# A change to a kernel

A Trainium2 kernel in raw Bass. Each change is traced through the code before it is run; then its result is given, and at the end why.

## The inputs

From the reference program:

~~~python
kernel_name = 'mk_xattn_ffn_d1_seqx_r8_b8fdf1'
~~~

The reference program's inputs, by name, type and shape:

~~~text
x: float32 [64, 64, 128]
ctx_1024: float32 [64, 64, 128]
L0_xattn_Wq: float32 [128, 128]
L0_xattn_bq: float32 [128]
L0_xattn_Wkv: float32 [256, 128]
L0_xattn_bkv: float32 [256]
L0_xattn_q_gamma: float32 [8]
L0_xattn_k_gamma: float32 [8]
L0_ffn_w1: float32 [128, 512]
L0_ffn_b1: float32 [512]
L0_ffn_w2: float32 [512, 128]
L0_ffn_b2: float32 [128]
~~~

## The kernel

This version passes the check below. Parts that the changes do not touch are left out, as marked.

~~~python
from contextlib import ExitStack
import numpy as np
import concourse.bass as bass
from concourse import mybir
F32 = mybir.dt.float32
F16 = mybir.dt.float16
I32 = mybir.dt.int32
ALU = mybir.AluOpType
ACT = mybir.ActivationFunctionType
AX = mybir.AxisListType
P = 128
BATCH, SEQ, DIM = 64, 64, 128
TOKENS = BATCH * SEQ
HEADS, DH = 16, 8
FF = 512
TILES = TOKENS // P
STEPS = TILES // 2
PAIRS = HEADS // 2
# ... lines 19 to 22 left out
VW = 16
GT = 4
GROUPS = TILES // GT
GTOK = GT * P
CH = FF // P
UNITS = 2
UW = CH // UNITS * GTOK
# ... lines 30 to 33 left out
FIX = 256.0
ROUND = 12582912.0
SEG = 64
def xattn_ffn(nc, x_d, ctx_d, wq_d, bq_d, wkv_d, bkv_d, gq_d, gk_d, w1_d, b1_d, w2_d, b2_d, out_d):
# ... lines 38 to 42 left out
    def runs(n, count):
        return not isinstance(n, int) or 0 <= n < count
    ctx = ExitStack()
    with ctx:
        def sb(name, shape, dt=F32):
            return ctx.enter_context(nc.sbuf_tensor(name, shape, dt))
        def ps(name, shape, dt=F32):
            return ctx.enter_context(nc.psum_tensor(name, shape, dt))
        ident = sb("ident", [P, P])
        ident16 = sb("ident16", [P, P], F16)
        ones16 = sb("ones16", [P, P], F16)
# ... lines 54 to 57 left out
        round_out = sb("round_out", [P, 1])
        gelu_lo = sb("gelu_lo", [P, 1])
        gelu_hi = sb("gelu_hi", [P, 1])
# ... lines 61 to 66 stand in the diff
        bv_rep = sb("bv_rep", [P, 4, 2, DH])
        gq_rep = sb("gq_rep", [P, DH])
        gk_rep = sb("gk_rep", [P, DH])
# ... lines 70 to 76 stand in the diff
        b_mid = sb("b_mid", [3, B_END], F16)
        b_pick = sb("b_pick", [3, B_END])
        b_parts = sb("b_parts", [P, B_END], F16)
        x_all = sb("x_all", [P, TOKENS])
        c_in = [sb(f"c_in{k}", [P, 2, DIM]) for k in range(2)]
# ... lines 82 to 91 left out
        xcT = sb("xcT", [P, 2, 2, P])
        qk_sq = sb("qk_sq", [P, 2, 2, DIM])
        ms = sb("ms", [P, 4 * HEADS])
        ms_ln = sb("ms_ln", [P, 4 * HEADS])
        rms_inv = sb("rms_inv", [P, 4 * HEADS])
        qk_hat = sb("qk_hat", [P, 2, 2, DIM])
        parts = sb("parts", [P, 2 * K_BASE + 32], F16)
        def side(which):
            return parts[:, K_BASE * which:K_BASE * which + SIDE].rearrange("p (t r) -> p t r", t=2)
        def slot(which, n):
            return parts[:, K_BASE * which:K_BASE * which + SIDE].rearrange("p (g s d) -> p g s d", s=4, d=DH)[:, :, n, :]
        def both(offset, stride):
            return parts[:, offset:offset + 2 * stride].rearrange("p (w r) -> p w r", w=2)[:, :, 0:SIDE].rearrange(
                "p w (g s d) -> p w g s d", s=4, d=DH)
        high_slots = both(0, K_BASE + DH)[:, :, :, 0:2, :]
# ... lines 107 to 113 stand in the diff
        gqk_sq = sb("gqk_sq", [P, DH])
        bound_sq = sb("bound_sq", [P, 1])
        minus_max = sb("minus_max", [P, TILES * HEADS], F16)
        row_max = sb("row_max", [P, 4, KT])
        x_guard = sb("x_guard", [P, DIM])
        c_guard = sb("c_guard", [P, DIM])
        xn_guard = sb("xn_guard", [P, 1, DIM])
        x2T = [sb(f"x2T{k}", [P, GTOK]) for k in range(2)]
        hz = [sb(f"hz{u}", [P, UW]) for u in range(UNITS)]
        seg0 = [sb(f"seg0{u}", [P, UW]) for u in range(UNITS)]
        frac = [sb(f"frac{u}", [P, UW], I32) for u in range(UNITS)]
# ... lines 125 to 146 stand in the diff
        S = {n: ctx.enter_context(nc.semaphore(n)) for n in names}
        def wait(eng, name, value):
            if not isinstance(value, int) or value > 0:
                eng.wait_ge(S[name], value)
        def wait_alone(eng, name, value):
            wait(eng, name, value)
            if not isinstance(value, int):
# ... lines 154 to 156 left out
        def guarded(eng, tile_stages):
            eng.wait_ge(S["bound_sq_ready"], 1)
            bits = eng.value_load(bound_sq[0:1, 0:1].bitcast(I32))
            with eng.If(bits > SAFE_BITS):
                with eng.Fori(0, TILES) as t:
                    tile_stages(t)
# ... lines 163 to 169 stand in the diff
                wait(sp, "x_loaded", s * 16)
                sp.dma_start(x_all[:, bass.ds(s * 2 * P, 2 * P)].rearrange("p (t d) -> p t d", t=2),
                             x_tok[:, bass.ds(s * 2, 2), :]).then_inc(S["x_loaded"], 16)
            def load_c(s, par):
                wait(sp, "c_loaded", s * 16)
                wait(sp, "c_free", s * 16 if not isinstance(s, int) or s > 1 else 0)
                sp.dma_start(c_in[par][:], c_tok[:, bass.ds(s * 2, 2), :]).then_inc(S["c_loaded"], 16)
            load_x(0)
            for gg in range(2):
                for half in range(2):
                    at = B_Q + 64 * gg + 32 * half
                    sp.dma_start(b_rows[:, at:at + 32].rearrange("p (i d) -> p i d", d=DH),
                                 bq_d[64 * gg:64 * gg + 64].rearrange("(i f d) -> f i d", f=2, d=DH)[half].unsqueeze(0).to_broadcast([3, 4, DH])).then_inc(S["small_loaded"], 16)
# ... lines 183 to 208 left out
            with sp.Fori(0, GROUPS) as g:
                sp.wait_ge(S["y_ready"], g + 1)
                sp.dma_start(out_tok[:, bass.ds(g * GT, GT), :],
                             x_all[:, bass.ds(g * GTOK, GTOK)].rearrange("p (t d) -> p t d", t=GT)).then_inc(S["y_stored"], 16)
            sp.wait_ge(S["y_stored"], 16 * GROUPS)
        @block.gpsimd
        def _(pool):
# ... lines 216 to 223 left out
            def layer_norm(out, x, mean, spread, times, n, sems, count):
                var_done, rstd_done, centred, done = (S[name] for name in sems)
                g.tensor_scalar(var_eps[:, 0:n], spread, times, LN_EPS, ALU.mult, ALU.add).then_inc(var_done, 1)
                g.tensor_tensor(out, x.rearrange("p (t d) -> p t d", t=n), mean.to_broadcast([P, n, DIM]), ALU.subtract).then_inc(centred, 1)
# ... lines 228 to 231 left out
                g.tensor_tensor(out, out, rstd[:, 0:n].unsqueeze(2).to_broadcast([P, n, DIM]), ALU.mult).then_inc(done, 1)
            def norm_x(s):
                wait(pool, "ln_stats", s + 1)
                wait_alone(pool, "in_t", s)
                layer_norm(xn[:], x_all[:, bass.ds(s * 2 * P, 2 * P)], stats[:, :, 1:2], stats[:, :, 2], 1.0 / DIM, 2,
                           ("ln_var", "ln_rstd", "xn_centred", "xn_ready"), s + 1)
            def rstd_x2(s):
                wait(pool, "ln2_stats", s + 1)
                wait_alone(pool, "xn2_ready", 2 * s)
# ... lines 241 to 251 stand in the diff
                g.tensor_tensor(low_slot, qk_hat[:].rearrange("p w t (h d) -> p w (t h) d", d=DH), high_slots[:, :, :, 0, :],
                                ALU.subtract).then_inc(S["lo_ready"], 1)
# ... lines 254 to 257 left out
            def step(s):
                if runs(s + 2, STEPS):
                    norm_x(s + 2)
# ... lines 261 to 267 stand in the diff
            g.tensor_copy(ident16[:], ident[:]).then_inc(S["consts_ready"], 1)
            g.memset(ones16[:], 1.0).then_inc(S["consts_ready"], 1)
            step(-2)
            g.memset(parts[:], 0.0).then_inc(S["parts_zeroed"], 1)
            pool.wait_ge(S["parts_zeroed"], 1)
            g.memset(slot(1, 3)[:, :, 0], 1.0).then_inc(S["parts_zeroed"], 1)
            pool.wait_ge(S["v_zeroed"], 2)
            for k in range(2):
                for half in range(2):
# ... lines 277 to 282 stand in the diff
                layer_norm(xn_guard[:], x_guard[:], moments[:, :, 0:1], moments[:, :, 1], 1.0, 1, ("g_var", "g_rstd", "g_centred", "g_xn"), t + 1)
            guarded(pool, guard)
            for s in range(-1, LOOP_FROM):
                step(s)
            with pool.Fori(LOOP_FROM // 2, LOOP_TO // 2) as j:
                step(2 * j)
                step(2 * j + 1)
            for s in range(LOOP_TO, STEPS - 1):
                step(s)
            def f_interpolate(gr, u):
                n = UNITS * gr + u
                wait(pool, "slope_done", n + 1)
                if gr + 1 < GROUPS:
                    wait(pool, "frac_ready", n + UNITS + 1)
                g.tensor_tensor(y_raw[u][:], g_lo[n % 3][:], y_raw[u][:], ALU.add).then_inc(S[f"gelu{u}_done"], 1)
# ... lines 298 to 306 left out
        def _(act):
            a = nc.scalar
            for dst, src in ((wq_raw[:], wq_d), (wkv_raw[:], wkv_v)):
                act.dma_start(dst, src).then_inc(S["wqkv_loaded"], 16)
            a.preload_act_table_set("natural_log_exp_and_others")
# ... lines 312 to 322 stand in the diff
                wait(act, "ms_logged", s + 1)
                wait(act, "qk_normed", s)
                a.activation(rms_inv[:], ms_ln[:], ACT.Exp, scale=-0.5).then_inc(S["rms_ready"], 1)
            def copy_parts(s):
                wait(act, "parts_t", 2 * s + 1)
                wait(act, "scores_ready", 4 * s)
                a.activation(partsT[0][:].rearrange("p q k n -> p (q k n)"), bank_qkT, ACT.Copy).then_inc(S["parts_t_copied0"], 1)
            def copy_outT(s):
                wait(act, "pv_done", s + 1)
                wait(act, "out_back", s)
                a.activation(outT[:].rearrange("p t g n -> p (t g n)"), bank_o[:], ACT.Copy).then_inc(S["outT_copied"], 1)
            def exps(s, i):
                wait(act, "scores_ready", 4 * s + i + 1)
                wait(act, "pv_done", s)
                a.activation(probs[i][:].rearrange("p t g n -> p (t g n)"), bank_s(i), ACT.Exp).then_inc(S["probs_ready"], 1)
            def step(s):
                if runs(s + 1, STEPS):
                    square(s + 1)
                if runs(s, STEPS):
                    copy_parts(s)
                if runs(s + 1, STEPS):
                    rms(s + 1)
                if runs(s - 1, STEPS):
                    copy_outT(s - 1)
                if runs(s + 2, STEPS):
                    copy_in(s + 2)
                if runs(s, STEPS):
                    for i in range(4):
                        exps(s, i)
            act.wait_ge(S["setup_dve"], 5)
            def guard(t):
# ... lines 354 to 360 stand in the diff
                a.activation(rms_inv[:, 0:2 * HEADS], ms_ln[:, 0:2 * HEADS], ACT.Exp, scale=-0.5).then_inc(S["g_rms"], 1)
                act.wait_ge(S["g_parts_t"], t + 1)
                a.activation(partsT[0][:].rearrange("p q k n -> p (q k n)"), bank_qkT, ACT.Copy).then_inc(S["g_parts_copied"], 1)
            guarded(act, guard)
            for s in range(-2, LOOP_FROM):
                step(s)
            with act.Fori(LOOP_FROM // 2, LOOP_TO // 2) as j:
                step(2 * j)
                step(2 * j + 1)
            for s in range(LOOP_TO, STEPS - 2):
                step(s)
# ... lines 372 to 378 stand in the diff
                wait(act, "frac_ready", n - 1)
                a.activation(hz[u][:], banks_s[u][:], ACT.Identity, bias=round_c[:]).then_inc(S["hz_ready"], 1)
            def gelu_low(gr, u):
# ... lines 382 to 385 left out
                a.activation(g_lo[n % 3][:], seg0[u][:], ACT.Gelu, bias=gelu_lo[:], scale=1.0 / FIX).then_inc(S["glo_ready"], 1)
            def gelu_high(gr, u):
                n = UNITS * gr + u
                wait(act, "slope_done", n)
# ... lines 390 to 396 stand in the diff
            def unit(stage, n):
                if n < UNITS * GROUPS:
                    stage(n // UNITS, n % UNITS)
            def group(gr):
# ... lines 401 to 408 left out
                unit(round_hidden, n + 4)
                if gr + 3 < GROUPS:
# ... lines 411 to 417 stand in the diff
            copy_parts(last)
            copy_x2(0)
# ... lines 420 to 425 left out
            a.preload_act_table(ACT.Gelu)
# ... lines 427 to 437 left out
        def _(dve):
            v = nc.vector
            for dst, value in ((rms_eps, RMS_EPS), (round_c, ROUND), (round_out, ROUND / FIX),
                               (gelu_lo, -ROUND / FIX), (gelu_hi, (SEG - ROUND) / FIX)):
                v.memset(dst[:], value).then_inc(S["setup_dve"], 1)
            v.memset(b_parts[:], 0.0).then_inc(S["b_zeroed"], 1)
            for k in range(2):
                v.memset(v_blk[k][:, :, :, :, :].rearrange("p b q h e -> p (b q h e)"), 0.0).then_inc(S["v_zeroed"], 1)
# ... lines 446 to 456 left out
            def norm_x2(s):
                wait(dve, "ln2_rstd", s + 1)
                for t in range(2):
                    v.tensor_scalar(xn2_all[:, tok(s, t, 2)], x_all[:, tok(s, t, 2)], stats2[:, t, 1:2], rstd2[:, t:t + 1],
                                    ALU.subtract, ALU.mult).then_inc(S["xn2_ready"], 1)
            def mean_square(s):
                wait(dve, "qk_squared", s + 1)
                wait(dve, "ms_logged", s)
                v.tensor_reduce(ms[:], qk_sq[:].rearrange("p w t (h d) -> p (w t h) d", d=DH), AX.X, ALU.add).then_inc(S["ms_ready"], 1)
            def normalise(s):
                wait(dve, "rms_ready", s + 1)
                wait(dve, "lo_ready", s)
                wait(dve, "hi_ready", s)
                v.tensor_tensor(qk_hat[:].rearrange("p w t (h d) -> p (w t h) d", d=DH),
                                bank_qk.rearrange("p (e d) -> p e d", d=DH),
                                rms_inv[:].unsqueeze(2).to_broadcast([P, 4 * HEADS, DH]), ALU.mult).then_inc(S["qk_normed"], 1)
# ... lines 473 to 479 stand in the diff
                v.tensor_copy(slot(0, 3)[:, :, 0].rearrange("p (t k i) -> p t k i", t=2, i=4),
                              minus_max[:, bass.ds(s * 2 * HEADS, 2 * HEADS)].rearrange("p (t i k) -> p t k i", t=2, i=4)).then_inc(S["shift_ready"], 1)
            def copy_parts(s):
                wait(dve, "parts_t", 2 * s + 2)
                wait(dve, "scores_ready", 4 * s)
# ... lines 485 to 491 stand in the diff
                                    bank_in[rows, 0:4 * 64].rearrange("p (b q d) -> p b q d", b=4, d=DH),
                                    bv_rep[rows, :, :, :].rearrange("p i g d -> p (i g) d").unsqueeze(1).to_broadcast([64, 4, PAIRS, DH]),
                                    ALU.add).then_inc(S["v_evac"], 1)
            def heads_out(s):
                wait(dve, "out_back", s + 1)
                wait(dve, "x1_ready", s)
                o = bank_o[:].rearrange("p (c e) -> p c e", e=VW)
                v.reciprocal(den_inv[:], o[:, :, DH]).then_inc(S["den_ready"], 1)
                wait(dve, "den_ready", s + 1)
                v.tensor_tensor(attn[:].rearrange("p (c d) -> p c d", d=DH), o[:, :, 0:DH],
                                den_inv[:].unsqueeze(2).to_broadcast([P, 2 * HEADS, DH]), ALU.mult).then_inc(S["attn_ready"], 1)
            def step(s, par):
                if runs(s + 1, STEPS):
                    mean_square(s + 1)
# ... lines 506 to 516 stand in the diff
                if runs(s - 2, STEPS):
                    norm_x2(s - 2)
                if runs(s + 3, STEPS):
                    ln_statistics(s + 3)
            step(-3, 1)
# ... lines 522 to 528 stand in the diff
                    v.tensor_copy(wkT[:, 8 * gg + 4 * half:8 * gg + 4 * half + 4, :], kvT[:, half::2, :, 0]).then_inc(S["w_ready"], 1)
                    v.tensor_copy(wvT[:, half, :, gg, :], kvT[:, half::2, :, 1]).then_inc(S["w_ready"], 1)
            done = 5
            def setup(instruction, then=True):
                nonlocal done
                instruction.then_inc(S["setup_dve"], 1)
                done += 1
                if then:
                    dve.wait_ge(S["setup_dve"], done)
            def bias_parts(cols, stage, ready):
                if stage == 0:
                    setup(v.tensor_copy(b_hi[:, cols], b_rows[:, cols]))
                    setup(v.tensor_tensor(b_rest[:, cols], b_rows[:, cols], b_hi[:, cols], ALU.subtract))
                elif stage == 1:
                    setup(v.tensor_copy(b_mid[:, cols], b_rest[:, cols]))
                    setup(v.tensor_tensor(b_rest[:, cols], b_rest[:, cols], b_mid[:, cols], ALU.subtract))
                elif stage == 2:
                    setup(v.tensor_scalar(b_pick[:, cols], b_hi[:, cols], ident[0:3, 0:1], None, ALU.mult))
                    setup(v.scalar_tensor_tensor(b_pick[:, cols], b_mid[:, cols], ident[0:3, 1:2], b_pick[:, cols], ALU.mult, ALU.add))
                else:
                    v.scalar_tensor_tensor(b_parts[0:3, cols], b_rest[:, cols], ident[0:3, 2:3], b_pick[:, cols],
                                           ALU.mult, ALU.add).then_inc(S[ready], 1)
            dve.wait_ge(S["small_loaded"], 16 * 7)
            dve.wait_ge(S["identity_ready"], 1)
            dve.wait_ge(S["b_zeroed"], 1)
            kv = bkv_rep[:].rearrange("p (h d e) -> p h d e", d=DH, e=2)
# ... lines 555 to 560 stand in the diff
                for half in range(2):
                    at = B_K + 64 * gg + 32 * half
                    setup(v.tensor_copy(b_rows[:, at:at + 32].rearrange("p (i d) -> p i d", d=DH), kv[0:3, 8 * gg + half:8 * gg + 8:2, :, 0]),
                          then=(gg == 1 and half == 1))
            for stage in range(4):
                bias_parts(slice(B_Q, B_1), stage, "bqk_ready")
            for half in range(2):
                rows = slice(64 * half, 64 * half + 64)
                for gg in range(2):
                    setup(v.tensor_copy(bv_rep[rows, :, gg, :], kv[rows, 8 * gg + half:8 * gg + 8:2, :, 1]), then=(half == 1 and gg == 1))
            def guard(t):
# ... lines 572 to 575 left out
                dve.wait_ge(S["g_squared"], t + 1)
                v.tensor_reduce(ms[:, 0:2 * HEADS], qk_sq[:, 0, :, :].rearrange("p q (h d) -> p (q h) d", d=DH), AX.X, ALU.add).then_inc(S["g_ms"], 1)
                dve.wait_ge(S["g_rms"], t + 1)
                hat = qk_hat[:, 0, :, :].rearrange("p t (h d) -> p (t h) d", d=DH)
# ... lines 580 to 588 stand in the diff
                for j in range(2):
                    v.tensor_reduce(row_max[:, 2 * j:2 * j + 2, :],
                                    banks_s[j][:].rearrange("p (i k n) -> p i k n", i=2, n=64)[:, :, 0:KT, :],
                                    AX.X, ALU.max).then_inc(S["g_max"], 1)
                dve.wait_ge(S["g_max"], 2 * t + 2)
                v.tensor_scalar(minus_max[:, bass.ds(t * HEADS, HEADS)], row_max[:].rearrange("p i k -> p (i k)"),
                                -1.0, LOWEST_SHIFT, ALU.mult, ALU.max).then_inc(S["g_done"], 1)
            dve.wait_ge(S["xn_ready"], 1)
            dve.wait_ge(S["parts_zeroed"], 2)
            guarded(dve, guard)
            def ffn_weights():
# ... lines 600 to 619 stand in the diff
                wait(dve, "ghi_ready", n - 1)
                wait(dve, "glo_ready", n - 1)
                v.tensor_scalar(seg0[u][:].bitcast(I32), hz[u][:].bitcast(I32), -SEG, None, ALU.bitwise_and).then_inc(S["seg_ready"], 1)
            def f_fraction(gr, u):
                n = UNITS * gr + u
                wait(dve, "slope_done", n - 1)
                v.tensor_scalar(frac[u][:], hz[u][:].bitcast(I32), SEG - 1, None, ALU.bitwise_and).then_inc(S["frac_ready"], 1)
            def f_rise(gr, u):
# ... lines 628 to 640 stand in the diff
                v.tensor_scalar(act_q[u][:].rearrange("p c n -> p (c n)"), y_raw[u][:], ROUND / FIX, ROUND / FIX, ALU.add, ALU.subtract).then_inc(S[f"actq{u}_ready"], 1)
            def f_out(gr):
                wait(dve, "ffr_ready", gr + 1)
                xs = x_all[:, gr * GTOK:(gr + 1) * GTOK]
                v.scalar_tensor_tensor(xs, bank_o[:], ROUND / FIX, xs, ALU.subtract, ALU.add).then_inc(S["y_ready"], 1)
# ... lines 646 to 674 left out
            dve.wait_ge(S["slope_done"], UNITS * GROUPS)
            v.tensor_tensor(y_raw[1][:], g_lo[(UNITS * GROUPS - 1) % 3][:], y_raw[1][:], ALU.add).then_inc(S["gelu1_done"], 1)
# ... lines 677 to 679 left out
        def _(pe):
            t_ = nc.tensor
            pe.wait_ge(S["wqkv_loaded"], 16 * 2)
            pe.wait_ge(S["identity_ready"], 1)
            t_.transpose(bank_qk[:, 0:DIM], wq_raw[:], ident[:])
            for c in range(2):
                last = t_.transpose(bank_qk[:, DIM * (c + 1):DIM * (c + 2)], wkv_raw[:, c, :], ident[:])
            last.then_inc(S["w_transposed"], 1)
            def bias(bank, b0, width, times):
                t_.matmul(bank.rearrange("p (t d) -> p t d", t=times), ones16[:],
                          b_parts[:, b0:b0 + width].unsqueeze(1).to_broadcast([P, times, width]), start=True, stop=False)
# ... lines 691 to 696 stand in the diff
                wait(pe, "xn_ready", s + 1)
                for t in range(2):
                    last = t_.transpose(bank_in[:, P * t:P * t + P], xn[:, t, :], ident[:])
                last.then_inc(S["in_t"], 1)
            def project_qk(s):
                if isinstance(s, int) and s == 0:
# ... lines 703 to 717 stand in the diff
                        last = t_.matmul(bank_in[64 * half:64 * half + 64, 64 * b:64 * b + 64],
                                         xcT[:, 1, b // 2, 64 * (b % 2):64 * (b % 2) + 64], w, start=True, stop=True)
                last.then_inc(S["v_proj"], 1)
            def transpose_parts(s, t):
                if t == 0:
                    wait(pe, "hi_ready", s + 1)
                    wait(pe, "shift_ready", s + 1)
                    wait(pe, "lo_ready", s + 1)
                if t == 0:
                    wait(pe, "parts_t_copied1", s)
                else:
                    wait(pe, "parts_t_copied0", s + 1)
                for which in range(2):
                    rows = side(which)[:, t, :]
                    for k in range(KT):
                        c0 = (which * KT + k) * P
                        last = t_.transpose(bank_qkT[:, c0:c0 + P], rows[:, P * k:P * k + P], ident16[:])
                last.then_inc(S["parts_t"], 1)
            def scores(s, t):
                wait(pe, ("parts_t_copied0", "parts_t_copied1")[t], s + 1)
                for i in range(4):
# ... lines 739 to 741 left out
                    for k in range(KT):
                        half, gg = k % 2, k // 2
# ... lines 744 to 750 left out
            def times_v(s, t, par):
                if t == 0:
                    wait(pe, "probs_ready", 4 * s + 4)
                    wait(pe, "v_evac", 2 * s + 2)
                    wait(pe, "attn_ready", s)
                for gg in range(2):
                    for b in range(2):
                        for i in range(4):
                            c0 = (2 * t + gg) * P + 64 * b
                            last = t_.matmul(bank_o[ROWS * i:ROWS * i + ROWS, c0:c0 + 64],
                                             v_blk[par][:, 2 * t + b, 2 * i + gg, :, :].rearrange("p h e -> p (h e)"),
                                             probs[i][:, t, gg, 64 * b:64 * b + 64],
                                             start=True, stop=True, tile_position=(0, ROWS * i))
                if t == 1:
                    last.then_inc(S["pv_done"], 1)
            def out_back(s):
                wait(pe, "outT_copied", s + 1)
                for a in range(4):
# ... lines 769 to 802 stand in the diff
                for which in range(2):
                    rows = side(which)[:, 0, :]
                    for k in range(KT):
                        c0 = (which * KT + k) * P
                        last = t_.transpose(bank_qkT[:, c0:c0 + P], rows[:, P * k:P * k + P], ident16[:])
                last.then_inc(S["g_parts_t"], 1)
                pe.wait_ge(S["g_parts_copied"], t + 1)
                for i in range(4):
                    rg = slice(ROWS * i, ROWS * i + ROWS)
                    for k in range(KT):
                        for b in range(2):
                            cols = slice(64 * b, 64 * b + 64)
                            last = t_.matmul(bank_s(i)[cols, 64 * k:64 * k + 64], partsT[0][rg, 0, k, cols], partsT[0][rg, 1, k, cols],
                                             start=True, stop=True, tile_position=(ROWS * i, 64 * b))
                last.then_inc(S["g_scores"], 1)
            guarded(pe, guard)
# ... lines 819 to 831 stand in the diff
                for t in range(GT):
                    last = t_.transpose(bank_in[:, P * t:P * t + P], xn2_all[:, (GT * gr + t) * P:(GT * gr + t + 1) * P], ident[:])
                last.then_inc(S["x2_t"], 1)
            ones_row = ones16[:, 0:1].to_broadcast([P, GTOK])
            def hidden(gr, u):
                n = UNITS * gr + u
                wait(pe, "x2_t_copied", gr + 1)
                wait(pe, "hz_ready", n - 1)
                for c in range(CH // UNITS):
                    f0 = P * (CH // UNITS * u + c)
                    out = banks_s[u][:, GTOK * c:GTOK * (c + 1)]
                    t_.matmul(out, b_parts[:, B_1 + f0:B_1 + f0 + P], ones_row[:], start=True, stop=False)
                    last = t_.matmul(out, w1[:, f0:f0 + P], x2T[gr % 2][:], start=False, stop=True)
                last.then_inc(S["h_proj"], 1)
            def down(gr, u):
# ... lines 847 to 853 left out
                for t in range(GT):
                    out = bank_o[:, DIM * t:DIM * t + DIM]
                    for c in range(CH // UNITS):
                        last = t_.matmul(out, act_q[u][:, c, P * t:P * t + P], w2[:, CH // UNITS * u + c, :],
                                         start=False, stop=(u == UNITS - 1 and t == GT - 1 and c == CH // UNITS - 1))
                last.then_inc(S[("actq0_used", "ff_proj")[u]], 1)
            def group(gr):
# ... lines 861 to 865 left out
                    transpose_x2(gr + 3)
                down(gr, 0)
# ... lines 868 to 883 stand in the diff
            hidden_first(0)
            scores(last_step, 0)
            scores(last_step, 1)
# ... lines 887 to 893 stand in the diff
            transpose_x2(1)
            out_back(last_step)
# ... lines 896 to 903 left out
_OUTS = [((BATCH, SEQ, DIM), 'float32')]
# ... lines 905 to 921 left out
~~~

## The check

Each version is built for the chip and then run in the instruction-level simulator with its race detector on. The run must end, and the outputs must be finite and agree with the reference within bounds. A version can fail by a data race, a semaphore race, a deadlock, NaN or inf, wrong values, a read of memory that it has not written, or a refusal by the build. The simulator fills memory that was never written with NaN and refuses most reads of bytes that still belong to an earlier tile.

## Change 1, to the kernel above

~~~diff
--- before.py
+++ after.py
@@ -61,6 +61,7 @@
         wq_raw = sb("wq_raw", [P, DIM])
         wkv_raw = sb("wkv_raw", [P, 2, DIM])
         wqT = sb("wqT", [P, DIM])
+        wqgT = sb("wqgT", [P, DIM])
         wkT = sb("wkT", [P, HEADS, DH])
         wvT = sb("wvT", [P, 2, 4, 2, DH])
         bkv_rep = sb("bkv_rep", [P, 2 * DIM])
@@ -70,7 +71,7 @@
         gqk = sb("gqk", [P, DH])
         w1 = sb("w1", [P, FF])
         w2 = sb("w2", [P, CH, DIM])
-        B_Q, B_K, B_1, B_2, B_END = 0, DIM, 2 * DIM, 2 * DIM + FF, 3 * DIM + FF
+        B_Q, B_QG, B_K, B_1, B_2, B_END = 0, DIM, 2 * DIM, 3 * DIM, 3 * DIM + FF, 4 * DIM + FF
         b_rows = sb("b_rows", [3, B_END])
         b_rest = sb("b_rest", [3, B_END])
         b_hi = sb("b_hi", [3, B_END], F16)
@@ -107,7 +108,7 @@
         low_slot = both(2 * DH, K_BASE - 2 * DH)[:, :, :, 0, :]
         partsT = [sb(f"partsT{t}", [P, 2, KT, P], F16) for t in range(2)]
         probs = [sb(f"probs{i}", [P, 2, 2, P]) for i in range(4)]
-        v_blk = [sb(f"v_blk{k}", [P, 4, PAIRS, 2, VW]) for k in range(2)]
+        v_blk = [sb(f"v_blk{k}", [P, 4, PAIRS, 2, VW]) for k in range(4)]
         outT = sb("outT", [P, 2, 2, P])
         den_inv = sb("den_inv", [P, 2 * HEADS])
         attn = sb("attn", [P, 2 * DIM])
@@ -125,22 +126,23 @@
         g_lo = [sb(f"g_lo{k}", [P, UW]) for k in range(3)]
         y_raw = [sb(f"y_raw{u}", [P, UW]) for u in range(UNITS)]
         act_q = [sb(f"act_q{u}", [P, UW // GTOK, GTOK]) for u in range(UNITS)]
-        bank_in = ps("bank_in", [P, 512])
-        g_hi = ps("g_hi", [P, UW])
-        bank_qk = g_hi[:, 0:512]
-        bank_qkT = g_hi[:, 512:1024].bitcast(F16)
+        banks_p = ps("banks_p", [P, 1536])
+        bank_in = banks_p[:, 0:512]
+        g_hi = banks_p[:, 512:1536]
+        bank_qk = banks_p[:, 512:1024]
+        bank_qkT = banks_p[:, 1024:1536].bitcast(F16)
         bank_o = ps("bank_o", [P, 512])
         banks_s = [ps(f"banks_s{t}", [P, 1024]) for t in range(2)]
         def bank_s(i):
             return banks_s[i // 2][:, 512 * (i % 2):512 * (i % 2 + 1)]
         names = """wqkv_loaded small_loaded ffw_loaded identity_set identity_ready consts_set consts_ready
-            b_zeroed v_zeroed parts_zeroed blocks_set w_transposed w_ready setup_dve gqk_ready bqk_ready ffn_ready
+            b_zeroed v_zeroed parts_zeroed blocks_set w_transposed wq_ready w_ready setup_dve gqk_ready bqk_ready ffn_ready
             x_loaded c_loaded c_free ln_stats ln_var ln_rstd xn_centred xn_ready
-            in_t in_t_copied qk_proj qk_squared ms_ready ms_logged rms_ready qk_normed q_scaled
+            in_t in_t_copied qk_proj qk_squared ms_ready ms_logged rms_ready qk_normed
             hi_ready shift_ready lo_ready parts_t parts_t_copied0 parts_t_copied1 scores_ready probs_ready v_proj v_evac
             pv_done outT_copied out_back den_ready attn_ready x1_ready
             bound_sq_ready g_done g_loaded g_stats g_moments g_var g_rstd g_centred g_xn g_in_t g_in_copied
-            g_qk g_squared g_ms g_logged g_rms g_normed g_scaled g_high g_parts_t g_parts_copied g_scores g_max
+            g_qk g_squared g_ms g_logged g_rms g_normed  g_high g_parts_t g_parts_copied g_scores g_max
             ln2_stats ln2_var ln2_rstd xn2_ready x2_t x2_t_copied h_first hz_first h_proj hz_ready
             seg_ready frac_ready glo_ready ghi_ready rise_ready slope_done gelu0_done gelu1_done actq0_ready actq1_ready
             actq0_used ff_proj ffr_ready y_ready y_stored""".split()
@@ -163,7 +165,7 @@
                 eng.wait_ge(S["g_done"], TILES + 1)
         def tok(step_or_group, tile, tiles_per):
             return bass.ds((step_or_group * tiles_per + tile) * P, P)
-        LOOP_FROM, LOOP_TO = 2, STEPS - 4
+        LOOP_FROM, LOOP_TO = 4, STEPS - 4
         @block.sync
         def _(sp):
             def load_x(s):
@@ -241,11 +243,6 @@
                 g.tensor_scalar(var_eps2[:], stats2[:, :, 2], 1.0 / DIM, LN_EPS, ALU.mult, ALU.add).then_inc(S["ln2_var"], 1)
                 pool.wait_ge(S["ln2_var"], s + 1)
                 g.tensor_tensor(rstd2[:], var_eps2[:], minus_half[:], ALU.pow).then_inc(S["ln2_rstd"], 1)
-            def scale_q(s):
-                wait(pool, "qk_normed", s + 1)
-                q = qk_hat[:, 0, :, :].rearrange("p t (h d) -> p (t h) d", d=DH)
-                g.tensor_tensor(q, q, gqk[:, :].unsqueeze(1).to_broadcast([P, 2 * HEADS, DH]),
-                                ALU.mult).then_inc(S["q_scaled"], 1)
             def lows(s):
                 wait(pool, "hi_ready", s + 1)
                 wait(pool, "parts_t", 2 * s)
@@ -261,7 +258,6 @@
                 if runs(s - 2, STEPS):
                     rstd_x2(s - 2)
                 if runs(s + 1, STEPS):
-                    scale_q(s + 1)
                     lows(s + 1)
                 if runs(s - 1, STEPS):
                     residual(s - 1)
@@ -277,6 +273,14 @@
                     wait(pool, "blocks_set", 2 * k + half)
                     g.memset(v_blk[k][64 * half:64 * half + 64, :, :, half, DH:DH + 1].rearrange("p b q e -> p b (q e)"), 1.0).then_inc(S["blocks_set"], 1)
             pool.wait_ge(S["blocks_set"], 4)
+            for k in range(2, 4):
+                g.memset(v_blk[k][:, :, :, :, :].rearrange("p b q h e -> p (b q h e)"), 0.0).then_inc(S["v_zeroed"], 1)
+            pool.wait_ge(S["v_zeroed"], 4)
+            for k in range(2, 4):
+                for half in range(2):
+                    wait(pool, "blocks_set", 2 * k + half)
+                    g.memset(v_blk[k][64 * half:64 * half + 64, :, :, half, DH:DH + 1].rearrange("p b q e -> p b (q e)"), 1.0).then_inc(S["blocks_set"], 1)
+            pool.wait_ge(S["blocks_set"], 8)
             pool.wait_ge(S["gqk_ready"], 1)
             def guard(t):
                 wait_alone(pool, "g_moments", t + 1)
@@ -312,11 +316,12 @@
             def copy_in(s):
                 wait(act, "in_t", s + 1)
                 wait(act, "v_proj", s)
-                a.activation(xcT[:].rearrange("p a t n -> p (a t n)"), bank_in[:], ACT.Copy).then_inc(S["in_t_copied"], 1)
+                a.activation(xcT[:].rearrange("p a t n -> p (a t n)"), bank_in, ACT.Copy).then_inc(S["in_t_copied"], 1)
             def square(s):
                 wait(act, "qk_proj", s + 1)
                 wait(act, "ms_ready", s)
-                a.activation(qk_sq[:].rearrange("p t q d -> p (t q d)"), bank_qk, ACT.Square).then_inc(S["qk_squared"], 1)
+                a.activation(qk_sq[:].rearrange("p w t d -> p w (t d)"),
+                             banks_p[:, 256:1280].rearrange("p (w r) -> p w r", w=2)[:, :, 0:2 * DIM], ACT.Square).then_inc(S["qk_squared"], 1)
             def rms(s):
                 wait(act, "ms_ready", s + 1)
                 a.activation(ms_ln[:], ms[:], ACT.Ln, bias=rms_eps[:], scale=1.0 / DH).then_inc(S["ms_logged"], 1)
@@ -354,7 +359,8 @@
                 act.wait_ge(S["g_in_t"], t + 1)
                 a.activation(xcT[:, :, 0, :], bank_in[:, 0:2 * P].rearrange("p (a n) -> p a n", a=2), ACT.Copy).then_inc(S["g_in_copied"], 1)
                 act.wait_ge(S["g_qk"], t + 1)
-                a.activation(qk_sq[:, 0, :, :].rearrange("p q d -> p (q d)"), bank_qk[:, 0:2 * DIM], ACT.Square).then_inc(S["g_squared"], 1)
+                a.activation(qk_sq[:, 0, :, :],
+                             banks_p[:, 256:1024].rearrange("p (w r) -> p w r", w=2)[:, :, 0:DIM], ACT.Square).then_inc(S["g_squared"], 1)
                 act.wait_ge(S["g_ms"], t + 1)
                 a.activation(ms_ln[:, 0:2 * HEADS], ms[:, 0:2 * HEADS], ACT.Ln, bias=rms_eps[:], scale=1.0 / DH).then_inc(S["g_logged"], 1)
                 act.wait_ge(S["g_logged"], t + 1)
@@ -372,7 +378,7 @@
             def copy_x2(gr):
                 wait(act, "x2_t", gr + 1)
                 wait(act, "h_proj", UNITS * (gr - 1))
-                a.activation(x2T[gr % 2][:], bank_in[:], ACT.Copy).then_inc(S["x2_t_copied"], 1)
+                a.activation(x2T[gr % 2][:], bank_in, ACT.Copy).then_inc(S["x2_t_copied"], 1)
             def round_hidden(gr, u):
                 n = UNITS * gr + u
                 wait(act, "h_proj", n + 1)
@@ -390,7 +396,7 @@
                 if n == 0:
                     act.wait_ge(S["hz_first"], 1)
                     act.wait_ge(S["parts_t_copied1"], STEPS)
-                a.activation(g_hi[:], seg0[u][:], ACT.Gelu, bias=gelu_hi[:], scale=1.0 / FIX).then_inc(S["ghi_ready"], 1)
+                a.activation(g_hi, seg0[u][:], ACT.Gelu, bias=gelu_hi[:], scale=1.0 / FIX).then_inc(S["ghi_ready"], 1)
             def round_out_ff(gr):
                 wait(act, "ff_proj", gr + 1)
                 a.activation(bank_o[:], bank_o[:], ACT.Identity, bias=round_out[:]).then_inc(S["ffr_ready"], 1)
@@ -411,7 +417,7 @@
                     copy_x2(gr + 3)
             def round_first(c):
                 act.wait_ge(S[("h_first", "h_proj")[c]], 1)
-                a.activation(hz[0][:, GTOK * c:GTOK * (c + 1)], (bank_qk, bank_in[:])[c], ACT.Identity,
+                a.activation(hz[0][:, GTOK * c:GTOK * (c + 1)], (bank_qk, bank_in)[c], ACT.Identity,
                              bias=round_c[:]).then_inc(S[("hz_first", "hz_ready")[c]], 1)
             last = STEPS - 1
             step(last - 1)
@@ -473,7 +479,7 @@
             def highs(s):
                 if isinstance(s, int) and s == 0:
                     dve.wait_ge(S["parts_zeroed"], 2)
-                wait(dve, "q_scaled", s + 1)
+                wait(dve, "qk_normed", s + 1)
                 wait(dve, "parts_t", 2 * s)
                 hat = qk_hat[:].rearrange("p w t (h d) -> p w (t h) d", d=DH)
                 v.tensor_copy(high_slots, hat.unsqueeze(3).to_broadcast([P, 2, 2 * HEADS, 2, DH])).then_inc(S["hi_ready"], 1)
@@ -485,7 +491,9 @@
                 v.tensor_copy(partsT[1][:].rearrange("p q k n -> p (q k n)"), bank_qkT).then_inc(S["parts_t_copied1"], 1)
             def bias_v(s, par):
                 wait(dve, "v_proj", s + 1)
-                wait(dve, "pv_done", s - 1)
+                wait(dve, "pv_done", s - 3)
+                if isinstance(s, int) and s == 2:
+                    dve.wait_ge(S["blocks_set"], 8)
                 for half in range(2):
                     rows = slice(64 * half, 64 * half + 64)
                     v.tensor_tensor(v_blk[par][rows, :, :, half, 0:DH],
@@ -506,11 +514,11 @@
                 if runs(s - 2, STEPS):
                     ln2_statistics(s - 2)
                 if runs(s + 1, STEPS):
-                    bias_v(s + 1, 1 - par)
-                    normalise(s + 1)
+                    bias_v(s + 1, (par + 1) % 4)
                 if runs(s, STEPS):
                     copy_parts(s)
                 if runs(s + 1, STEPS):
+                    normalise(s + 1)
                     highs(s + 1)
                 if runs(s - 1, STEPS):
                     heads_out(s - 1)
@@ -522,7 +530,7 @@
             dve.wait_ge(S["w_transposed"], 1)
             for gg in range(2):
                 v.tensor_copy(wqT[:].rearrange("p (g f i d) -> p g i f d", g=2, f=2, d=DH)[:, gg],
-                              bank_qk[:, 64 * gg:64 * gg + 64].rearrange("p (i f d) -> p i f d", f=2, d=DH)).then_inc(S["w_ready"], 1)
+                              bank_qk[:, 64 * gg:64 * gg + 64].rearrange("p (i f d) -> p i f d", f=2, d=DH)).then_inc(S["wq_ready"], 1)
             for gg in range(2):
                 kvT = bank_qk[:, DIM + DIM * gg:2 * DIM + DIM * gg].rearrange("p (h d e) -> p h d e", d=DH, e=2)
                 for half in range(2):
@@ -555,6 +563,11 @@
             setup(v.tensor_tensor(gqk[:], gq_rep[:], gk_rep[:], ALU.mult))
             v.tensor_scalar(gqk[:], gqk[:], float(DH) ** -0.5, None, ALU.mult).then_inc(S["gqk_ready"], 1)
             dve.wait_ge(S["gqk_ready"], 1)
+            dve.wait_ge(S["wq_ready"], 2)
+            v.tensor_tensor(wqgT[:].rearrange("p (h d) -> p h d", d=DH), wqT[:].rearrange("p (h d) -> p h d", d=DH),
+                            gqk[:].unsqueeze(1).to_broadcast([P, HEADS, DH]), ALU.mult).then_inc(S["w_ready"], 1)
+            setup(v.tensor_tensor(b_rows[:, B_QG:B_K].rearrange("p (h d) -> p h d", d=DH), b_rows[:, B_Q:B_QG].rearrange("p (h d) -> p h d", d=DH),
+                                  gqk[0:3, :].unsqueeze(1).to_broadcast([3, HEADS, DH]), ALU.mult), then=False)
             setup(v.tensor_tensor(gqk_sq[:], gqk[:], gqk[:], ALU.mult))
             v.tensor_reduce(bound_sq[:], gqk_sq[:], AX.X, ALU.max).then_inc(S["bound_sq_ready"], 1)
             for gg in range(2):
@@ -580,9 +593,6 @@
                 v.tensor_tensor(hat, bank_qk[:, 0:2 * DIM].rearrange("p (e d) -> p e d", d=DH),
                                 rms_inv[:, 0:2 * HEADS].unsqueeze(2).to_broadcast([P, 2 * HEADS, DH]), ALU.mult).then_inc(S["g_normed"], 1)
                 dve.wait_ge(S["g_normed"], t + 1)
-                q = hat[:, 0:HEADS, :]
-                v.tensor_tensor(q, q, gqk[:, :].unsqueeze(1).to_broadcast([P, HEADS, DH]), ALU.mult).then_inc(S["g_scaled"], 1)
-                dve.wait_ge(S["g_scaled"], t + 1)
                 for which in range(2):
                     v.tensor_copy(slot(which, 1)[:, 0:HEADS, :], hat[:, HEADS * which:HEADS * which + HEADS, :]).then_inc(S["g_high"], 1)
                 dve.wait_ge(S["g_scores"], t + 1)
@@ -600,20 +610,22 @@
                 dve.wait_ge(S["ffw_loaded"], 16 * 4)
                 v.tensor_scalar(w1[:], w1[:], FIX, None, ALU.mult).then_inc(S["ffn_ready"], 1)
                 setup(v.tensor_scalar(b_rows[:, B_1:B_2], b_rows[:, B_1:B_2], FIX, None, ALU.mult))
-            step(-2, 0)
+            step(-2, 2)
             ffn_weights()
-            step(-1, 1)
+            step(-1, 3)
             bias_parts(slice(B_1, B_END), 0, "ffn_ready")
             step(0, 0)
             bias_parts(slice(B_1, B_END), 1, "ffn_ready")
             bias_parts(slice(B_1, B_END), 2, "ffn_ready")
             step(1, 1)
             bias_parts(slice(B_1, B_END), 3, "ffn_ready")
-            with dve.Fori(LOOP_FROM // 2, LOOP_TO // 2) as j:
-                step(2 * j, 0)
-                step(2 * j + 1, 1)
+            for s in range(2, LOOP_FROM):
+                step(s, s)
+            with dve.Fori(LOOP_FROM // 4, LOOP_TO // 4) as j:
+                for k in range(4):
+                    step(4 * j + k, k)
             for s in range(LOOP_TO, STEPS):
-                step(s, s % 2)
+                step(s, s % 4)
             def f_segment(gr, u):
                 n = UNITS * gr + u
                 wait(dve, "hz_ready", n + 1)
@@ -628,13 +640,13 @@
                 n = UNITS * gr + u
                 wait(dve, "ghi_ready", n + 1)
                 wait(dve, "glo_ready", n + 1)
-                v.tensor_tensor(g_hi[:], g_hi[:], g_lo[n % 3][:], ALU.subtract).then_inc(S["rise_ready"], 1)
+                v.tensor_tensor(g_hi, g_hi, g_lo[n % 3][:], ALU.subtract).then_inc(S["rise_ready"], 1)
             def f_slope(gr, u):
                 n = UNITS * gr + u
                 wait(dve, "rise_ready", n + 1)
                 wait(dve, "frac_ready", n + 1)
                 wait(dve, f"actq{u}_ready", gr)
-                v.scalar_tensor_tensor(y_raw[u][:], g_hi[:], 1.0 / SEG, frac[u][:], ALU.mult, ALU.mult).then_inc(S["slope_done"], 1)
+                v.scalar_tensor_tensor(y_raw[u][:], g_hi, 1.0 / SEG, frac[u][:], ALU.mult, ALU.mult).then_inc(S["slope_done"], 1)
             def f_round(gr, u):
                 wait(dve, f"gelu{u}_done", gr + 1)
                 wait(dve, ("actq0_used", "ff_proj")[u], gr)
@@ -691,6 +703,7 @@
             def transpose_in(s, par):
                 wait(pe, "c_loaded", (s + 1) * 16)
                 wait(pe, "v_evac", 2 * s)
+                wait(pe, "qk_squared", s)
                 for t in range(2):
                     last = t_.transpose(bank_in[:, P * (2 + t):P * (3 + t)], c_in[par][:, t, :], ident[:])
                 last.then_inc(S["c_free"], 32 if isinstance(s, int) and s == 0 else 16)
@@ -703,15 +716,19 @@
                     pe.wait_ge(S["bqk_ready"], 1)
                 wait(pe, "qk_normed", s)
                 t_.matmul(bank_qk.rearrange("p (w t d) -> p w t d", w=2, t=2), ones16[:],
-                          b_parts[:, B_Q:B_1].rearrange("p (w d) -> p w d", w=2).unsqueeze(2).to_broadcast([P, 2, 2, DIM]), start=True, stop=False)
+                          b_parts[:, B_QG:B_1].rearrange("p (w d) -> p w d", w=2).unsqueeze(2).to_broadcast([P, 2, 2, DIM]), start=True, stop=False)
                 wait(pe, "in_t_copied", s + 1)
+                bias(bank_in[:, 2 * DIM:4 * DIM], B_Q, DIM, 2)
                 for t in range(2):
-                    for which, w in ((0, wqT[:]), (1, wkT[:].rearrange("p h d -> p (h d)"))):
+                    t_.matmul(bank_in[:, DIM * (2 + t):DIM * (3 + t)], xcT[:, 0, t, :], wqT[:], start=False, stop=(t == 1))
+                for t in range(2):
+                    for which, w in ((0, wqgT[:]), (1, wkT[:].rearrange("p h d -> p (h d)"))):
                         out = bank_qk[:, DIM * (2 * which + t):DIM * (2 * which + t + 1)]
                         last = t_.matmul(out, xcT[:, which, t, :], w, start=False, stop=(t == 1 and which == 1))
                 last.then_inc(S["qk_proj"], 1)
             def project_v(s):
                 wait(pe, "in_t_copied", s + 1)
+                wait(pe, "qk_squared", s + 1)
                 for b in range(4):
                     for half in range(2):
                         w = wvT[:, half, :, :, :].rearrange("p i g d -> p (i g d)")
@@ -769,34 +786,39 @@
                     last = t_.transpose(bank_o[:, P * a:P * a + P], outT[:, a // 2, a % 2, :], ident[:])
                 last.then_inc(S["out_back"], 1)
             def step(s, par):
+                if runs(s, STEPS):
+                    transpose_parts(s, 0)
+                if runs(s - 1, STEPS):
+                    times_v(s - 1, 0, (par + 3) % 4)
                 if runs(s + 1, STEPS):
                     project_v(s + 1)
                 if runs(s, STEPS):
-                    transpose_parts(s, 0)
+                    transpose_parts(s, 1)
                 if runs(s - 1, STEPS):
-                    times_v(s - 1, 0, 1 - par)
-                    times_v(s - 1, 1, 1 - par)
+                    times_v(s - 1, 1, (par + 3) % 4)
                 if runs(s, STEPS):
-                    transpose_parts(s, 1)
                     scores(s, 0)
                 if runs(s + 2, STEPS):
-                    transpose_in(s + 2, par)
+                    transpose_in(s + 2, par % 2)
                 if runs(s, STEPS):
                     scores(s, 1)
                 if runs(s - 1, STEPS):
                     out_back(s - 1)
                 if runs(s + 2, STEPS):
                     project_qk(s + 2)
-            pe.wait_ge(S["w_ready"], 10)
+            pe.wait_ge(S["wq_ready"], 2)
+            pe.wait_ge(S["w_ready"], 9)
             pe.wait_ge(S["consts_ready"], 2)
             def guard(t):
                 pe.wait_ge(S["g_xn"], t + 1)
                 t_.transpose(bank_in[:, 0:P], xn_guard[:, 0, :], ident[:])
                 t_.transpose(bank_in[:, P:2 * P], c_guard[:], ident[:]).then_inc(S["g_in_t"], 1)
                 pe.wait_ge(S["bqk_ready"], 1)
-                bias(bank_qk[:, 0:2 * DIM], B_Q, 2 * DIM, 1)
+                bias(bank_qk[:, 0:2 * DIM], B_QG, 2 * DIM, 1)
                 pe.wait_ge(S["g_in_copied"], t + 1)
-                t_.matmul(bank_qk[:, 0:DIM], xcT[:, 0, 0, :], wqT[:], start=False, stop=False)
+                bias(bank_in[:, 2 * DIM:3 * DIM], B_Q, DIM, 1)
+                t_.matmul(bank_in[:, 2 * DIM:3 * DIM], xcT[:, 0, 0, :], wqT[:], start=False, stop=True)
+                t_.matmul(bank_qk[:, 0:DIM], xcT[:, 0, 0, :], wqgT[:], start=False, stop=False)
                 t_.matmul(bank_qk[:, DIM:2 * DIM], xcT[:, 1, 0, :], wkT[:].rearrange("p h d -> p (h d)"),
                           start=False, stop=True).then_inc(S["g_qk"], 1)
                 pe.wait_ge(S["g_high"], 2 * t + 2)
@@ -819,13 +841,13 @@
             for s in range(-2, LOOP_FROM):
                 if s == 0:
                     pe.wait_ge(S["parts_zeroed"], 2)
-                    pe.wait_ge(S["blocks_set"], 4)
-                step(s, s % 2)
-            with pe.Fori(LOOP_FROM // 2, LOOP_TO // 2) as j:
-                step(2 * j, 0)
-                step(2 * j + 1, 1)
+                    pe.wait_ge(S["blocks_set"], 8)
+                step(s, s % 4)
+            with pe.Fori(LOOP_FROM // 4, LOOP_TO // 4) as j:
+                for k in range(4):
+                    step(4 * j + k, k)
             for s in range(LOOP_TO, STEPS - 1):
-                step(s, s % 2)
+                step(s, s % 4)
             def transpose_x2(gr):
                 wait(pe, "xn2_ready", GT * (gr + 1))
                 wait(pe, "x2_t_copied", gr)
@@ -868,16 +890,16 @@
                 if gr + 2 < GROUPS:
                     hidden(gr + 2, 1)
             def hidden_first(c):
-                out = (bank_qk, bank_in[:])[c]
+                out = (bank_qk, bank_in)[c]
                 t_.matmul(out, b_parts[:, B_1 + P * c:B_1 + P * c + P], ones_row[:], start=True, stop=False)
                 t_.matmul(out, w1[:, P * c:P * c + P], x2T[0][:], start=False, stop=True).then_inc(S[("h_first", "h_proj")[c]], 1)
             last_step = STEPS - 1
             pe.wait_ge(S["v_evac"], 2 * STEPS)
             transpose_x2(0)
             transpose_parts(last_step, 0)
-            times_v(last_step - 1, 0, 0)
+            times_v(last_step - 1, 0, (last_step - 1) % 4)
             transpose_parts(last_step, 1)
-            times_v(last_step - 1, 1, 0)
+            times_v(last_step - 1, 1, (last_step - 1) % 4)
             pe.wait_ge(S["ffn_ready"], 2)
             pe.wait_ge(S["qk_normed"], STEPS)
             pe.wait_ge(S["x2_t_copied"], 1)
@@ -887,7 +909,7 @@
             hidden_first(1)
             out_back(last_step - 1)
             for t in range(2):
-                times_v(last_step, t, 1)
+                times_v(last_step, t, last_step % 4)
             pe.wait_ge(S["probs_ready"], 4 * STEPS)
             hidden(0, 1)
             pe.wait_ge(S["hz_ready"], 1)
~~~

### Trace

1. Hunks in order.
 - Setup tensors: `wqgT` is new. Bias columns become B_Q=0, B_QG=128, B_K=256, B_1=384, B_2=896, B_END=1024. `v_blk` goes from 2 to 4 slots.
 - PSUM: `banks_p` [P,1536] replaces `bank_in` and `g_hi`; `bank_in`, `bank_qk`, `bank_qkT` and `g_hi` become views of it.
 - Semaphores: `wq_ready` added, `q_scaled` and `g_scaled` removed. LOOP_FROM goes from 2 to 4.
 - Pool: `scale_q` removed; slots 2 and 3 are zeroed and given ones.
 - ACT: `square` and its guard twin read two banks; `[:]` is dropped elsewhere.
 - DVE: `highs` waits `qk_normed`; `bias_v` waits `pv_done` s-3; `normalise` moves behind `copy_parts`; `wqgT` and the B_QG bias are built; loops take four steps per trip.
 - PE: `project_qk` adds an unscaled q in `bank_in`; `step` is reordered; `qk_squared` waits are added; slot numbers are mod 4.

2. Space. PSUM holds 3 + 1 + 2·2 = 8 banks, as before (1+2+1+4). SBUF grows by 8192 for `v_blk`, 512 for `wqgT`, and 128 columns × 18 B = 2304, in all 11008 B per partition. The printed large tensors (`x_all` 16 KiB, the FFN buffers about 52 KiB, the rest) come to well below the roughly 208 KiB usable that the Trainium skill's SBUF page states. Some declarations are left out, so the total cannot be formed exactly.

3. Do the two-bank reads pick the right columns? In `square`, `banks_p[:, 256:1280]` splits into w of 512, columns 0:256 of each: 256:512, the q part of `bank_in`, and 768:1024, which is `bank_qk[:, 256:512]`, the k half. The output is [P,2,256], ordered w, t, d, and `mean_square` reads (w t h). In the guard, 256:1024 splits into w of 384: 256:384 and 640:768, the latter being `bank_qk[:, 128:256]`, guard k. Both match. The page on advanced details says trn2 may read several PSUM banks in one instruction.

4. Is the arithmetic kept? `wqgT` scales each (h d) column of `wqT` by gqk[d], and B_QG scales the bias likewise. The rms comes from unscaled q; `normalise` multiplies scaled q in `bank_qk` by it. That equals the old q·rms·gqk. The permutation is on heads only, so scaling by d commutes. `b_parts[:, B_QG:B_1]` is 256 wide, w=2: QG, K. `bias_parts(slice(B_Q, B_1))` covers all 384 columns.

5. Are the setup products ordered? `wq_ready` gets 2, and DVE waits 2 before `wqgT`. `gqk_ready` is waited before use. The B_QG write uses `then=False`, but the next `setup(... gqk_sq ...)` waits for the count that includes it, long before `b_hi` is formed. `w_ready`: 2·2·2 = 8 copies plus `wqgT` is 9; PE waits 9 and `wq_ready` 2. No DVE wait in the printed stretch needs a PE action beyond `w_transposed`.

6. The accumulation group in `bank_in`. `bias(bank_in[:, 2 * DIM:4 * DIM], B_Q, DIM, 2)` has start=True, which by the PSUM page clears bits for the whole bank but not data. It follows `in_t_copied` s+1, so the transposes have been evacuated. The two matmuls add onto 256:512. The `bank_qk` group opened earlier lies in another bank. `project_v` then starts again in 0:256, after `qk_squared` s+1.

7. Can two engines meet in `bank_in`? For tile s: transposes, ACT copy (`in_t_copied`), PE q matmuls, ACT square (`qk_squared` s+1), PE `project_v`, DVE `bias_v` (`v_evac` 2s+2), and the next `transpose_in(s+1)` waits `v_evac` 2(s+1) and `qk_squared` s+1. Each handover has a wait. For `bank_qk`: square, then ms, then rms, then `normalise`, then `qk_normed`, which `project_qk` awaits.

8. The guard's `bank_in`: does the next trip's transpose run over ACT's read? PE waits `g_high` 2t+2 within trip t, and that follows `g_normed`, `g_rms`, `g_squared`. Closed.

9. Slots of `v_blk`. DVE calls: step(-1,3) gives bias_v(0) slot 0; step(0,0) slot 1; step(1,1) bias_v(2) slot 2; steps 2 and 3 give slots 3 and 0; loop trips j=1,2 cover s=4..11; then 12..15. PE reads times_v(s-1) from (par+3)%4: step(1,1) slot 0, step(4,0) slot 3; the tail reads 14%4=2 and 15%4=3. PE begins with -2%4=2. For reuse, bias_v(4) waits `pv_done` 1, which is times_v(0), the last user of slot 0. ACT and Pool loops run j=2..5, also 4..11.

10. Initialising slots 2 and 3. Pool waits `v_zeroed` 2, which only DVE's two memsets can meet, since Pool's own increments are issued later; then 4. The ones follow, with `blocks_set` reaching 8, each step waited. bias_v(2) comes with an integer s, so its `blocks_set` 8 wait is emitted; bias_v(3) follows it. PE waits 8 before step(0). Lines 446–456 are left out.

11. Removal of `scale_q`. `highs` waits `qk_normed` s+1; `lows` waits `hi_ready` s+1, which follows it. `normalise(s+1)` still waits `lo_ready` and `hi_ready` s+1 before overwriting `qk_hat`. In the guard, the `g_normed` wait stays before the copies. The printed lines hold no remaining wait on either removed name.

12. Does the new order deadlock? Middle step s=6. PE: transpose_parts(6,0) needs highs(6), lows(6) from step 5, and `parts_t_copied1` 6. times_v(5,0) needs `probs_ready` 24 from ACT step 5, and attn 5. project_v(7) needs square(7), first in ACT step 6, fed by project_qk(7) of PE step 5 and `ms_ready` 7. transpose_parts(6,1) needs ACT copy_parts(6), which needs `parts_t` 13, given by transpose_parts(6,0). DVE: mean_square(7), bias_v(7) after project_v(7), copy_parts(6) after transpose_parts(6,1), normalise(7) after ACT rms(7), which stands after copy_parts(6). PE transpose_in(8) needs `v_evac` 16, from bias_v(7), already before. scores(6,1) needs copy_parts(6). copy_in(8) and copy_outT(5) follow `pv_done` 6, issued earlier on PE. project_qk(8) needs `qk_normed` 8, given by normalise(7). No cycle.

13. First and last trips. PE step(-2): transpose_in(0), project_qk(0) needs `bqk_ready` and copy_in(0). Step(-1): project_v(0) needs square(0), first runnable work of ACT step(-1). Last: PE step 14 runs project_v(15); then `v_evac` 32 precedes transpose_x2(0), and `qk_squared` 16 already held. Tail `hidden_first(0)` waits `qk_normed` 16. `g_hi` is written after `hz_first` and `parts_t_copied1` 16.

14. Weighing. Nothing found fails. The riskiest new access is ACT's read of `bank_in` in `square`, next to PE's `project_v` into the same bank; `wait(pe, "qk_squared", s + 1)` closes it, and `wait(pe, "qk_squared", s)` closes the following transposes. The unseen SP and DVE lines leave a small doubt. A pass is expected.

Verdict before the run: it passes the check (chance of passing: 88 in 100).

### Result

The version passed the check. It also gave the right result on a Trainium2 chip.

## Why change 1 passed

A near version failed with a data race:

~~~text
RaceCondition: Serialization hazard (Pool instruction with Q7 core 0 writing SBUF partitions 64-79 then Pool instruction with Q7 core 4 writing SBUF partitions 64-79): the earlier instruction is Pool instruction #21 and engine Pool is only synchronized with Pool instructions through #20 when the current instruction issues; two Q7 cores both reading, or both writing, the same 16 SBUF partitions at the same time can corrupt data and hang the Pool engine (seen on trn2 hardware). Make the Pool engine wait for the earlier instruction's completion before it issues the current one.
Earlier instruction:
[cut]
~~~

From that version to this one:

~~~diff
--- before.py
+++ after.py
@@ -273,4 +273,5 @@
                     wait(pool, "blocks_set", 2 * k + half)
                     g.memset(v_blk[k][64 * half:64 * half + 64, :, :, half, DH:DH + 1].rearrange("p b q e -> p b (q e)"), 1.0).then_inc(S["blocks_set"], 1)
+            pool.wait_ge(S["blocks_set"], 4)
             for k in range(2, 4):
                 g.memset(v_blk[k][:, :, :, :, :].rearrange("p b q h e -> p (b q h e)"), 0.0).then_inc(S["v_zeroed"], 1)
~~~

The place where this most easily breaks is Pool's own queue, between two groups of memsets. In slots 0 and 1, the ones memset with `half` = 1 starts at partition 64, so its Q7 core 0 writes partitions 64-79. The added `g.memset(v_blk[k][:, :, :, :, :]...` for `k` = 2 starts at partition 0, so its core 4 writes 64-79. The two write different buffers, yet the same partitions.

The rule comes from the message: two cores must not both write the same 16 partitions at once. The GPSIMD page adds that consecutive Pool instructions are no barrier between cores.

The near version lacked `pool.wait_ge(S["blocks_set"], 4)` ahead of `for k in range(2, 4):`. Before its fourth ones memset, Pool waits `blocks_set` 3, so one instruction stays uncovered. That fits "synchronized ... through #20" with #21 outstanding. The pair is likely that memset and the zeroing of slot 2, since the operands are cut.

With the line, all four ones have completed first. Afterwards `pool.wait_ge(S["v_zeroed"], 4)`, the waits 4 to 7 inside the new ones loop and the final `pool.wait_ge(S["blocks_set"], 8)` keep the later partition-64 memsets apart from Pool's full-width work.

The trace in hindsight. The forecast was right. Step 10 came nearest: it follows `v_zeroed` 2 and 4, `blocks_set` to 8 and DVE's wait before bias_v(2). It treats them as counts and initialisation order, though, and does not quote `pool.wait_ge(S["blocks_set"], 4)` or ask which Q7 cores write partitions 64-79. Step 14 names `square` and `project_v` in `bank_in` as the riskiest place. Those waits are sound, but the near run shows a second place that rests on a single line. Steps 2, 10 and 14 leave unseen lines open; the pass settles them for this version in the simulator as far as it ran them, and the chip run separately gave the right result.

To carry over. When Pool memsets are added behind others with a different start partition, work out which Q7 core writes each block of 16 partitions, even across separate buffers, and find the completion wait between the two.
